# A change to a kernel

A Trainium2 kernel in raw Bass. Each change is traced through the code before it is run; then its result is given, and at the end why.

## The inputs

The reference program's inputs, by name, type and shape:

~~~text
x: float32 [50000, 128]
src: int32 [25000]
dst: int32 [25000]
edge_attr_32: float32 [25000, 32]
L0_gnn_W1: float32 [128, 256]
L0_gnn_b1: float32 [256]
L0_gnn_Wf1: float32 [256, 256]
L0_gnn_bf1: float32 [256]
L0_gnn_Wf2: float32 [256, 256]
L0_gnn_bf2: float32 [256]
L0_gnn_W2: float32 [256, 128]
L0_gnn_b2: float32 [128]
L1_gnn_Wq: float32 [128, 128]
L1_gnn_bq: float32 [128]
L1_gnn_Wk: float32 [128, 128]
L1_gnn_bk: float32 [128]
L1_gnn_Wv: float32 [128, 128]
L1_gnn_bv: float32 [128]
L1_gnn_We: float32 [32, 128]
L1_gnn_Wskip: float32 [128, 128]
L1_gnn_bskip: float32 [128]
L1_gnn_W1: float32 [128, 128]
L1_gnn_b1: float32 [128]
L1_gnn_W2: float32 [128, 128]
L1_gnn_b2: float32 [128]
~~~

## The kernel

This version passes the check below. Parts that the changes do not touch are left out, as marked.

~~~python
import concourse.bass as bass
from concourse import mybir
F32 = mybir.dt.float32
F32R = mybir.dt.float32r
F16 = mybir.dt.float16
I32 = mybir.dt.int32
ALU = mybir.AluOpType
ACT = mybir.ActivationFunctionType
AX = mybir.AxisListType
P = 128
NODES, EDGES = 50000, 25000
D, H2 = 128, 256
HEADS, HC, ED = 4, 32, 32
TE = -(-EDGES // P)
TL = -(-(-(-NODES // P) - TE) // 8) * 8
TN = TE + TL
SLOTS, NPAD = TE * P, TN * P
# ... lines 18 to 23 left out
def skewed(eng, count, steps, ring=4, unrolled=False):
    most = max(lag for lag, _ in steps)
    head = -(-(most + ring) // ring) * ring
    turns = (count - head) // ring
    def turn(t, residue):
        for lag, body in steps:
            j = t - lag
            if not isinstance(j, int) or 0 <= j < count:
                body(j, (residue - lag) % ring)
    if unrolled or turns < 1:
        for t in range(count + most):
            turn(t, t % ring)
        return
    for t in range(head):
        turn(t, t % ring)
    end = head + ring * turns
    with eng.Fori(head, end - ring + 1, ring) as i:
        for c in range(ring):
            turn(i + c, c)
    for t in range(end, count + most):
        turn(t, t % ring)
# ... lines 45 to 52 left out
class Counts:
    def __init__(self):
        self.total = {}
    def phase(self, count, rates, ring=4):
        return Phase(self, count, rates, ring)
class Phase:
    def __init__(self, counts, count, rates, ring):
        self.counts, self.count, self.ring = counts, count, ring
        self.rate = {name: n for name, n in rates.items() if n}
        self.base = dict(counts.total)
# ... lines 63 to 69 left out
    def at(self, name, j, n=None):
        rate = self.rate[name]
        return j * rate + (self.base.get(name, 0) + (rate if n is None else n))
# ... lines 73 to 75 left out
    def end(self, name):
# ... lines 77 to 81 left out
def staggered(eng, blocks, size, early, steps, unrolled=False):
    def there(b, q):
        return not isinstance(b, int) or (0 <= b < blocks if early[q] else 0 < b <= blocks)
    def turn(b, odd, q):
# ... lines 86 to 94 left out
    end = 4 if unrolled else 4 + (blocks - 4) // 2 * 2
# ... lines 96 to 105 left out
class StaggerPhase:
    def __init__(self, counts, blocks, early, rates):
        self.base, self.rates, self.blocks, self.early = dict(counts.total), rates, blocks, early
        for name, r in rates.items():
            counts.total[name] = counts.total.get(name, 0) + blocks * sum(r)
    def at(self, name, b, q, n=None):
        r = self.rates[name]
        own = r[q] if n is None else n
        late = sum(x for x, e in zip(r, self.early) if not e)
        if isinstance(b, int) and b == 0:
            return self.base.get(name, 0) + sum(x for x, e in zip(r[:q], self.early) if e) + own
        if isinstance(b, int) and b == self.blocks:
            before = sum(x for x, e in zip(r[:q], self.early) if not e)
        else:
            before = sum(r[:q])
        return b * sum(r) + (self.base.get(name, 0) - late + before + own)
# ... lines 122 to 134 left out
    def end(self, name):
        return self.base.get(name, 0) + self.blocks * sum(self.rates[name])
def gnn_kernel(nc, a, out):
    tensors = {}
    def sb(name, shape, dt=F32):
        return nc.alloc_sbuf_tensor(name, list(shape), dt)
    def dram(name, shape, dt=F32):
        return nc.dram_tensor(name, list(shape), dt, kind="Internal").ap()
# ... lines 143 to 146 left out
    S = Sems()
    counts = Counts()
    pos_tab = dram("pos_tab", [NPAD, 2], I32)
    own_tab = dram("own_tab", [NPAD + LATE * P, 2], I32)
    xl_tab = dram("xl_tab", [NPAD, D])
    sum_tab = dram("sum_tab", [TE, P, P])
    deg_tab = dram("deg_tab", [3, SLOTS])
    z_tab = [dram(f"z{i}_tab", [NPAD, H2]) for i in range(4)]
    t_tab = [dram(f"t{i}_tab", [NPAD, H2]) for i in range(4)]
# ... lines 156 to 161 stand in the diff
    ident = sb("ident", [P, P])
    lead = sb("lead", [P, TE])
    carry = sb("carry", [P, TE])
# ... lines 165 to 171 stand in the diff
        tensors[name + "_w"] = sb(name + "_w", [P, ks, width])
    for name, width in (("b1", H2), ("bf1", H2), ("bf2", H2), ("b2", D)):
        tensors[name] = sb(name, [P, width])
    bf2_rows = sb("bf2_rows", [P, H2], F32R)
    psum = [nc.alloc_psum_tensor(f"bank{i}", [P, 512], F32) for i in range(8)]
    from contextlib import ExitStack
    m = dict(locals(), **tensors)
    with ExitStack() as passing:
        def early(name, shape, dt=F32):
            m[name] = passing.enter_context(nc.sbuf_tensor(name, list(shape), dt))
        early("own_key", [P, TE], I32)
# ... lines 183 to 190 stand in the diff
        early("ones_r", [P, P], F32R)
        early("bf2_parts", [P, H2], F32R)
        prepare(nc, a, S, counts, m)
        local_pass(nc, a, S, counts, m)
    with nc.sbuf_tensor("sums_all", [P, TE, P], F32) as sums_all:
        m["sums_all"] = sums_all
        coupled_stages(nc, a, S, counts, m)
        attention(nc, a, S, counts, m)
    return m
def prepare(nc, a, S, counts, m):
    ident, lead, carry, psum = m["ident"], m["lead"], m["carry"], m["psum"]
    from contextlib import ExitStack
    ctx = ExitStack()
# ... lines 204 to 210 stand in the diff
        next_f = sb("next_f", [P, TE])
        dst_hi = sb("dst_hi", [P, TE])
        dst_lo = sb("dst_lo", [P, TE])
# ... lines 214 to 220 left out
        odd_i = sb("odd_i", [P, TN], I32)
        odd_f = sb("odd_f", [P, TN])
        row_f = sb("row_f", [P, TN])
        ones = sb("ones", [P, P])
# ... lines 225 to 257 left out
        pos_rows = sb("pos_rows", [Q, 4, P, 2], I32)
        own_rows = sb("own_rows", [Q, 4, P, 2], I32)
        late_rows = sb("late_rows", [Q, 2, P, 2], I32)
        hot_deg, hot_tile, hot_part = psum[0], psum[1], psum[2]
        turns = TE // 4
        ph = counts.phase(turns, {"hot": 4, "hot_lead": 4, "counted": 4}, ring=2)
        NV = [0]
        with nc.Block() as block:
            @block.sync
            def _(sp):
# ... lines 268 to 275 stand in the diff
                               allow_small_or_imprecise_dtypes=True).then_inc(S["masks"], 1)
                nc.gpsimd.iota(pair_of[:].rearrange("p (j i) -> p j i", i=2), [[1, TE // 2], [0, 2]], base=0,
                               channel_multiplier=0, allow_small_or_imprecise_dtypes=True)
                nc.gpsimd.iota(row_of[:].rearrange("p (j i) -> p j i", i=2), [[0, TE // 2], [1, 2]], base=0,
                               channel_multiplier=2, allow_small_or_imprecise_dtypes=True)
# ... lines 281 to 296 stand in the diff
                for k in range(4):
                    last = nc.gpsimd.iota(own_rows[:, k, :, 1], [[1, P]], base=k * Q * P, channel_multiplier=P)
                last.then_inc(S["masks"], 1)
            @block.vector
            def _(dve):
                def link(ins):
                    NV[0] += 1
# ... lines 304 to 310 stand in the diff
                link(v.tensor_copy(next_f[:], next_i[:]))
                v.tensor_tensor(lead[:], dst_f[:], next_f[:], ALU.not_equal)
                link(v.tensor_copy(dst_hi[:], part_i[:]))
                v.tensor_copy(cols_h[:], cols[:])
                link(v.tensor_scalar(part_i[:], dst_i[:], P - 1, None, ALU.bitwise_and))
                v.tensor_copy(dst_lo[:], part_i[:])
                v.tensor_tensor(lead_tile[:], lead[:], pair_of[:], ALU.mult)
                v.tensor_tensor(lead_part[:], lead[:], row_of[:], ALU.mult)
                v.tensor_scalar(follow[:], lead[:], -1.0, 1.0, ALU.mult, ALU.add)
                link(v.memset(carry[:], 0.0))
                link(v.tensor_tensor(carry[:, 1:TE], dst_f[:, 1:TE], dst_f[:, 0:TE - 1], ALU.is_equal))
                cv = carry[:].rearrange("p (t i) -> p t i", i=2)
                link(v.tensor_scalar(cv[:, :, 0], cv[:, :, 0], ident[:, 0:1], None, ALU.mult))
                link(v.tensor_scalar(cv[:, :, 1], cv[:, :, 1], ident[:, P - 1:P], None, ALU.mult))
# ... lines 325 to 359 left out
        with nc.Block() as block:
            @block.vector
            def _(dve):
                v = nc.vector
                def link(ins):
                    NV[0] += 1
                    ins.then_inc(S["linked"], 1)
                    dve.wait_ge(S["linked"], NV[0])
                v.tensor_scalar(alone[:], hot_deg[:, 0:TN], 0.0, None, ALU.is_equal).then_inc(S["ranks"], 1)
# ... lines 369 to 434 left out
            def _(act):
# ... lines 436 to 438 left out
                nc.scalar.activation(found_turned[:, 0, :], psum[4][0:Q, :], ACT.Copy).then_inc(S["root"], 1)
# ... lines 440 to 445 left out
            def _(pool):
                g = nc.gpsimd
                n = [0]
                def link(ins):
                    n[0] += 1
                    ins.then_inc(S["keys_linked"], 1)
# ... lines 452 to 473 left out
            def _(pe):
# ... lines 475 to 481 left out
                def turned(bank, k, source, name):
                    nc.tensor.transpose(bank[0:Q, k * P:(k + 1) * P], source, ident[:]).then_inc(S[name], 1)
# ... lines 484 to 496 left out
                for n, bank in enumerate((psum[4], psum[0])):
                    for k in range(4):
                        pe.wait_ge(S["ranks"], 6 + 2 * k + 1 + n)
                        turned(bank, k, found[:, n, k * Q:(k + 1) * Q], "pos_turned")
# ... lines 501 to 508 left out
                for k in range(2):
                    turned(psum[1], k, late[:, k * Q:(k + 1) * Q], "pos_turned")
                pe.wait_ge(S["keys_linked"], 13)
                for k in range(4):
                    turned(psum[5], k, node_dinv[:, k * Q:(k + 1) * Q], "pos_turned")
# ... lines 514 to 526 stand in the diff
    def at(index):
        return bass.IndirectOffsetOnAxis(ap=index, axis=0)
    def find_own(t):
        pool.indirect_dma_start(out=three[:, t, 1:3], out_offset=None, in_=m["own_tab"],
                                in_offset=at(key[:, t:t + 1])).then_inc(S[f"own_found{t % 4}"], 16)
    for t in range(3):
        find_own(t)
        yield
    for t in range(TE):
        if t + 3 < TE:
            find_own(t + 3)
            yield
        pool.wait_ge(S[f"own_found{t % 4}"], 16 * (t // 4 + 1))
        pool.indirect_dma_start(out=m["pos_tab"], in_=three[:, t, 0:2], in_offset=None, out_offset=at(three[:, t, 2:3])
                                ).then_inc(S["placed"], 16)
        yield
# ... lines 543 to 545 left out
        pool.indirect_dma_start(out=xo[:, n % 4, t % 2, :], out_offset=None, in_=a["x"], in_offset=at(three[:, t, 2:3])
                                ).then_inc(S[f"xo_in{n % 4}"], 16)
        yield
    g.tensor_copy(m["dinv"][:], three[:, :, 1].bitcast(F32))
    g.tensor_copy(m["node_of"][:, 0:TE], three[:, :, 2])
    pool.wait_ge(S["placed"], 16 * TE)
    for t in range(TE):
# ... lines 553 to 559 stand in the diff
    with nc.sbuf_tensor("b_rest", [P, H2], F32) as b_rest, nc.sbuf_tensor("not_one", [P, 1], F32) as not_one:
        with nc.Block() as block:
            @block.sync
            def _(sp):
                for n, (name, ks, width, key) in enumerate(parts):
# ... lines 565 to 571 left out
            def _(act):
                act.wait_ge(S["weights_in"], 64)
                for n, (name, ks, width, _) in enumerate(parts):
                    last = nc.scalar.activation(m[name + "_hi"][:, 0:ks, :], m[name + "_w"][:], ACT.Copy)
                last.then_inc(S["w_hi"], 1)
                act.wait_ge(S["biases_in"], 64)
                nc.scalar.activation(m["bf2_parts"][:], m["bf2"][:], ACT.Copy).then_inc(S["b_hi"], 1)
# ... lines 579 to 583 left out
                nc.vector.tensor_scalar(not_one[:], m["ident"][:, 1:2], -1.0, 1.0, ALU.mult, ALU.add)
# ... lines 585 to 592 left out
                nc.vector.tensor_scalar(b_rest[:], b_rest[:], m["ident"][:, 1:2], None, ALU.mult
                                        ).then_inc(S["b_split"], 1)
# ... lines 595 to 601 left out
    n, last = 0, None
# ... lines 603 to 607 left out
        last = nc.tensor.matmul(out, bias[0][:], bias[1][:], start=False, stop=True)
# ... lines 609 to 611 left out
        last = nc.tensor.matmul(out, x(k), w[:, k, :], start=(k == 0), stop=(k == ks - 1 and not bias))
    if bias:
        last = nc.tensor.matmul(out, bias[0], bias[1], start=False, stop=True)
    return last
def local_pass(nc, a, S, counts, m):
    from contextlib import ExitStack
    ctx = ExitStack()
    def sb(name, shape, dt=F32):
        return ctx.enter_context(nc.sbuf_tensor(name, list(shape), dt))
    G, C = 4, 10
    R = 2 * G
    Q = G * C
    blocks = TL // (2 * G)
    kind = ["first"] + ["mid", "end"] * 4 + ["last"]
    early = [q % 2 == 0 for q in range(Q)]
    layer = [q // R + (0 if q % 2 == 0 else C // 2) for q in range(Q)]
    group = [q % R // 2 for q in range(Q)]
    psum, ident = m["psum"], m["ident"]
    v = nc.vector
    split_weights(nc, a, S, m)
    with ctx:
# ... lines 633 to 646 left out
        rows_f = rows_i[:].bitcast(F32)
        built = sb("lbuilt", [P, 2, 2, P])
# ... lines 649 to 673 left out
        ph = StaggerPhase(counts, blocks, early, rates)
        turns_of = [len(range(odd, blocks, 2)) for odd in range(2)]
        base = dict(counts.total)
# ... lines 677 to 705 left out
        with nc.Block() as block:
            @block.gpsimd
            def _(pool):
                tables = edge_tables(nc, a, S, m, pool, xo)
                def gather_x(b, q, odd):
# ... lines 711 to 717 left out
                    for i in range(2):
                        t = (b * G + group[q]) * 2 + i
                        pool.indirect_dma_start(
                            out=x_in[:, h, i, :], out_offset=None, in_=a["x"],
                            in_offset=bass.IndirectOffsetOnAxis(ap=m["local_node"][:, t:t + 1], axis=0)
                        ).then_inc(S[f"gathered{h}"], 16)
# ... lines 724 to 745 left out
            def _(sp):
                def keep(b, q, odd):
# ... lines 748 to 750 left out
                    sp.wait_ge(S[f"gathered{h}"], landed(f"gathered{h}", b, odd, 2, 2))
# ... lines 752 to 763 left out
                def store(b, q, odd):
# ... lines 765 to 787 left out
                def store_sums(b, q, odd):
# ... lines 789 to 792 left out
                    sp.dma_start(m["sum_tab"][n * 2:(n + 1) * 2, :, :].rearrange("t p f -> p t f"),
                                 built[:, n % 2, :, :]).then_inc(S[f"s_out{n % 2}"], 16)
                staggered(sp, blocks, Q, early,
                          [(0, load_rows), (3, load_again), (5, keep), (16, store), (17, store_own), (18, store_sums)],
                          unrolled=True)
# ... lines 798 to 801 left out
                for odd in range(2):
                    for g in range(G):
                        h = odd * G + g
                        sp.wait_ge(S[f"stored{h}"], counts.total[f"stored{h}"])
                        sp.wait_ge(S[f"stored_too{h}"], counts.total[f"stored_too{h}"])
            @block.tensor
            def _(pe):
                def turn(b, q, odd):
                    c, h = layer[q], odd * G + group[q]
                    if c == 0:
                        pe.wait_ge(S[f"gathered{h}"], landed(f"gathered{h}", block_of(b, q), odd, 2, 2))
# ... lines 813 to 822 left out
                    last.then_inc(S["turned"], 1)
                def multiply(b, q, odd):
# ... lines 825 to 841 left out
            def _(act):
                def high(b, q, odd):
                    n = H2 if layer[q] == 0 else 2 * H2
                    k = bank(b, q)
                    act.wait_ge(S["turned"], ph.at("turned", b, q))
# ... lines 847 to 849 left out
                    nc.scalar.activation(x_hi[:, k].rearrange("p k n -> p (k n)")[:, 0:n], psum[k][:, 0:n],
                                         ACT.Copy).then_inc(S["high"], 1)
# ... lines 852 to 864 left out
                def scale(b, q, odd):
# ... lines 866 to 869 left out
                    for i in range(2):
                        last = nc.scalar.activation(target[c][:, h, i, :], target[c][:, h, i, :], ACT.Copy,
                                                    scale=inv[:, h, i:i + 1])
# ... lines 873 to 884 left out
            def _(dve):
# ... lines 886 to 921 left out
                def take(b, q, odd):
# ... lines 923 to 958 left out
                def build(b, q, odd):
# ... lines 960 to 965 left out
                    if k == 0:
                        dve.wait_ge(S[f"s_rows{s}"], b * 32 + 16 * (n // 2 + 1))
                        v.tensor_copy(rows_f[:, s, :], rows_i[:, s, :]).then_inc(S["s_built"], 1)
                        return
                    if k == 2:
                        dve.wait_ge(S["s_built"], b * 8 + 2 * n + 1)
# ... lines 972 to 980 stand in the diff
def coupled_stages(nc, a, S, counts, m):
    from contextlib import ExitStack
    ctx = ExitStack()
    def sb(name, shape, dt=F32):
        t = ctx.enter_context(nc.sbuf_tensor(name, list(shape), dt))
        m[name] = t
        return t
# ... lines 988 to 1017 left out
def coupled_stage(nc, S, counts, m, kind, r, source, target, others):
    first, mid, end, final = (kind == k for k in ("first", "mid", "end", "last"))
    normed = first or mid
    rooted = normed or final
    pairs = TE // 2
# ... lines 1023 to 1026 left out
    v, psum, ident = nc.vector, m["psum"], m["ident"]
    own, rows, sums, y, u, rest = (m[n] for n in ("c_own", "c_rows", "sums_all", "y", "c_u", "c_rest"))
# ... lines 1029 to 1038 left out
    ph = counts.phase(pairs, {
        "gathered*": 32, "own_in*": 16, "sums_in*": 16 if first else 0, "degs_in*": 16 if by_pe else 0,
        "rest_begun": 1 if begun else 0, "others_in*": 16 * len(others), "scaled": 2 if first else 0, "carried": 2, "summed": 2,
        "own_scaled": 1 if first else 0, "u_set": 1, "turned": 1, "copied": 1,
        "product": 1, "taken": 1, "rest_set": n_rest, "squared": 1 if normed else 0,
        "chain": 2 if final else 0, "clamped": 1 if rooted else 0,
# ... lines 1045 to 1056 left out
    with nc.Block() as block:
        @block.sync
        def _(sp):
            def load(j, s):
                if past(j, 4):
                    sp.wait_ge(S["u_set"], ph.at("u_set", j - 4))
                if first:
# ... lines 1064 to 1066 left out
                    sp.dma_start(runs(own[:, s, :, :], D), tiles(m["xo_tab"], j, D)).then_inc(S[f"own_in{s}"], 16)
                else:
                    sp.dma_start(runs(own[:, s, :, :], H2), tiles(source, j, H2)).then_inc(S[f"own_in{s}"], 16)
# ... lines 1070 to 1083 left out
            if turned_degs:
                sp.wait_ge(S["degs_split"], 2)
                for n, part in enumerate((deg_hi, deg_hi, deg_lo)):
                    for k, tiles_ in enumerate((P, TE - P)):
# ... lines 1088 to 1091 left out
        def _(pool):
            def gather(j, s):
                if past(j, 4):
                    pool_wait(pool, S["summed"], ph.at("summed", j - 4), S["apart"])
                for i in range(2):
                    t = j * 2 + i
                    pool.indirect_dma_start(
                        out=rows[:, s, i, 0:win], out_offset=None, in_=source,
# ... lines 1100 to 1110 stand in the diff
                                        ).then_inc(S["inverted"], 1)
# ... lines 1112 to 1122 stand in the diff
                if rooted and j >= 8:
                    invert(j - 8, j % 4)
        @block.tensor
        def _(pe):
            def add_up(i):
                def step(j, s):
# ... lines 1129 to 1134 left out
                    nc.tensor.matmul(psum[s % 2][:, i * win:(i + 1) * win],
                                     sums[:, j * 2 + i, :],
                                     rows[:, s, i, 0:win], start=True, stop=True).then_inc(S["summed"], 1)
                return step
            def turn(j, s):
                pe.wait_ge(S["u_set"], ph.at("u_set", j))
                if past(j, 2):
                    pe.wait_ge(S["copied"], ph.at("copied", j - 2))
# ... lines 1143 to 1146 left out
                last.then_inc(S["turned"], 1)
            def multiply(i):
                def step(j, s):
                    if i == 0:
                        pe.wait_ge(S["copied"], ph.at("copied", j))
# ... lines 1152 to 1166 left out
            skewed(pe, pairs, [(0, add_up(0)), (2, turn), (3, multiply(0)), (0, add_up(1)), (3, multiply(1))],
                   unrolled=True)
        @block.scalar
        def _(act):
            n = ks * H2
            def copy(j, s):
                act.wait_ge(S["turned"], ph.at("turned", j))
                if past(j, 2):
                    act.wait_ge(S["product"], ph.at("product", j - 2))
                nc.scalar.activation(xt[:, s % 2].rearrange("p k n -> p (k n)")[:, 0:n], psum[2 + s % 2][:, 0:n],
                                     ACT.Copy).then_inc(S["copied"], 1)
            def scale_own(j, s):
                act.wait_ge(S[f"own_in{s}"], ph.ring_at("own_in", j, s))
                if past(j, 2):
                    act.wait_ge(S["turned"], ph.at("turned", j - 2))
                for i in range(2):
                    last = nc.scalar.activation(u[:, s % 2, i, 0:D], own[:, s, i, 0:D], ACT.Copy,
                                                scale=dinv[:, bass.ds(j * 2 + i, 1)])
# ... lines 1185 to 1191 left out
            def scale(j, s):
# ... lines 1193 to 1196 left out
            def square(j, s):
# ... lines 1198 to 1202 left out
                for i in range(2):
                    last = nc.scalar.activation(m["c_squares"][:, i, :], y[:, s, i, :], ACT.Square,
                                                scale=m["c_root_deg"][:, bass.ds(j * 2 + i, 1)],
                                                accum_out=ss[:, s, i:i + 1])
                last.then_inc(S["squared"], 1)
            def begin_rest(j, s):
# ... lines 1209 to 1211 left out
                nc.scalar.activation(rest[:, s % 2, :, :], zs[len(others) - 1][:, s, :, :], ACT.Copy,
                                     scale=1.5 if r == 0 else -1 / 3).then_inc(S["rest_begun"], 1)
            def store(j, s):
# ... lines 1215 to 1237 left out
        def _(dve):
# ... lines 1239 to 1252 left out
            def carry_on(i):
                p0 = (0, 96)[i]
                def step(j, s):
                    if i == 0:
                        dve.wait_ge(S[f"gathered{s}"], ph.ring_at("gathered", j, s))
# ... lines 1258 to 1278 left out
            def add_own(j, s):
                dve.wait_ge(S["summed"], ph.at("summed", j))
                dve.wait_ge(S[f"own_in{s}"], ph.ring_at("own_in", j, s))
                if past(j, 2):
                    dve.wait_ge(S["turned"], ph.at("turned", j - 2))
# ... lines 1284 to 1291 left out
            def add_rest(j, s):
                dve.wait_ge(S[f"others_in{s}"], ph.ring_at("others_in", j, s))
                count = [0]
                def rest_step(ins):
                    count[0] += 1
                    ins.then_inc(S["rest_set"], 1)
# ... lines 1298 to 1320 left out
            def take(j, s):
# ... lines 1322 to 1376 left out
def attention(nc, a, S, counts, m):
    from contextlib import ExitStack
    ctx = ExitStack()
    def sb(name, shape, dt=F32):
        t = ctx.enter_context(nc.sbuf_tensor(name, list(shape), dt))
        m[name] = t
        return t
    with ctx:
# ... lines 1385 to 1393 left out
        scores(nc, a, S, counts, m)
        shares_and_finish(nc, a, S, counts, m)
def scores(nc, a, S, counts, m):
    from contextlib import ExitStack
    ctx = ExitStack()
    def sb(name, shape, dt=F32):
# ... lines 1400 to 1412 stand in the diff
        w_edge = sb("a_w_edge", [K, 3 * D])
        w_edge_most = sb("a_w_edge_most", [K, 3 * D])
        w_edge_hi = sb("a_w_edge_hi", [K, 3 * D], F32R)
# ... lines 1416 to 1427 left out
        with nc.Block() as block:
            @block.sync
            def _(sp):
                for n, key in enumerate(("Wk", "Wv", "Wq")):
# ... lines 1432 to 1437 left out
                for n, key in enumerate(("bk", "bv", "bq")):
                    sp.dma_start(w_edge[3 * ED:K, n * D:(n + 1) * D], a["L1_gnn_" + key].partition_broadcast(2)
                                 ).then_inc(S["a_weights"], 16)
                for name, key in (("w_skip", "Wskip"), ("w_up", "W1"), ("w_down", "W2")):
# ... lines 1442 to 1457 stand in the diff
            @block.gpsimd
            def _(pool):
                nc.gpsimd.memset(m["neg_half"][:], -0.5).then_inc(S["a_constants"], 1)
                def gather(j, s):
# ... lines 1462 to 1475 stand in the diff
            def _(pe):
                pe.wait_ge(S["a_split"], 5)
                def turn(j, s):
# ... lines 1479 to 1486 stand in the diff
                    pe.wait_ge(S["edge_low"], ph.at("edge_low", j))
                    if past(j, 2):
                        pe.wait_ge(S["values"], ph.at("values", j - 2))
                        pe.wait_ge(S["weighed"], ph.at("weighed", j - 2))
                    for i in range(2):
# ... lines 1492 to 1496 left out
                                             start=False, stop=False)
                        for n, (x, w) in enumerate(((x_hi, w_hi), (x_hi, w_lo), (x_lo, w_hi))):
# ... lines 1499 to 1505 stand in the diff
                    act.wait_ge(S["turned"], ph.at("turned", j))
                    if past(j, 2):
                        act.wait_ge(S["product"], ph.at("product", j - 2))
# ... lines 1509 to 1514 stand in the diff
                def take(j, s):
                    act.wait_ge(S["product"], ph.at("product", j))
                    if past(j, 4):
                        act.wait_ge(S[f"stored{s}"], ph.ring_at("stored", j, s, back=1))
                    for i in range(2):
                        last = nc.scalar.activation(values[:, s, i, :], psum[2 + 2 * (s % 2) + i][:, D:2 * D], ACT.Copy)
                    last.then_inc(S["values"], 1)
                    if past(j, 2):
                        act.wait_ge(S["weighed"], ph.at("weighed", j - 2))
                    for i in range(2):
# ... lines 1525 to 1534 stand in the diff
                v.tensor_reduce(is_rest[:], ident[:, 2 * ED:3 * ED], AX.X, ALU.add).then_inc(S["a_split"], 1)
# ... lines 1536 to 1541 stand in the diff
                                    ident[3 * ED:K, :].unsqueeze(1).to_broadcast([2, 2, P]), 0.0, 1.0,
                                    ALU.mult, ALU.add)
                dve.wait_ge(S["a_weights"], 288)
                dve.wait_ge(S["a_high"], 2)
                dve.wait_ge(S["a_split"], 3)
                v.tensor_tensor(w_lo[:], m["w_kvq"][:], w_hi[:].bitcast(F32), ALU.subtract)
                v.tensor_tensor(w_edge_lo[:], w_edge[:], w_edge_hi[:].bitcast(F32), ALU.subtract)
                v.tensor_scalar(w_edge_most[:], w_edge_hi[:].bitcast(F32), not_rest[0:K, :], None, ALU.mult
                                ).then_inc(S["a_split"], 1)
                dve.wait_ge(S["a_split"], 4)
                v.scalar_tensor_tensor(w_edge_parts[:], w_edge_lo[:], is_rest[0:K, :], w_edge_most[:], ALU.mult, ALU.add
                                       ).then_inc(S["a_split"], 1)
                def low(j, s):
                    dve.wait_ge(S["copied"], ph.at("copied", j))
                    v.tensor_tensor(x_lo[:, s % 2, :], psum[s % 2][:], x_hi[:, s % 2, :].bitcast(F32), ALU.subtract
                                    ).then_inc(S["low"], 1)
                def edge_low(j, s):
                    dve.wait_ge(S["edge_high"], ph.at("edge_high", j))
# ... lines 1560 to 1578 left out
        for start, which, body in steps:
# ... lines 1580 to 1587 left out
def shares_and_finish(nc, a, S, counts, m):
    from contextlib import ExitStack
    ctx = ExitStack()
    def sb(name, shape, dt=F32):
        return ctx.enter_context(nc.sbuf_tensor(name, list(shape), dt))
    far, pairs, half = TL // 2, TE // 2, TE // 2
# ... lines 1594 to 1609 left out
    v, psum, ident = nc.vector, m["psum"], m["ident"]
# ... lines 1611 to 1614 left out
    ph = counts.phase(pairs, {"own_in*": 16, "weighed": 1, "carried": 2, "summed": 2,
                              "den": 3, "shared": 1})
# ... lines 1617 to 1622 left out
    with ctx:
# ... lines 1624 to 1626 left out
        ends = sb("r_ends", [P, w])
# ... lines 1628 to 1631 left out
        row = sb("r_row", [2, P])
# ... lines 1633 to 1638 left out
        rows = sb("w_rows", [P, 4, 2, wide])
# ... lines 1640 to 1645 left out
        up = sb("fl_up", [P, 2, 2 * P])
        down = sb("fl_down", [P, 2, 2 * P])
# ... lines 1648 to 1653 left out
        with nc.Block() as block:
            @block.sync
            def _(sp):
# ... lines 1657 to 1669 left out
                def row_move(d):
                    def step(_):
                        sp.wait_ge(S["r_ready"], 2 + 3 * d)
                        for n in range(2):
                            sp.dma_start(row0[0:1, n, 0:P], row[n:n + 1, :]).then_inc(S["r_moved"], 16)
# ... lines 1675 to 1682 left out
                def load(j):
# ... lines 1684 to 1686 left out
                    sp.dma_start(run(v_in[:, s, :, :]), pair_rows(m["v_tab"], j)
                                 ).then_inc(S[f"own_in{s}"], 16)
                def far_load(j):
                    s = j % 4
                    if j >= 4:
                        sp.wait_ge(S["turned"], fp.at("turned", j - 4))
                    sp.dma_start(run(x_in[:, s, :, :]), pair_rows(m["x1_tab"], order[j])).then_inc(S[f"far_in{s}"], 16)
# ... lines 1694 to 1703 left out
            def _(pool):
# ... lines 1705 to 1715 left out
                def scatter(j):
                    pool.wait_ge(S["done"], fp.at("done", j))
                    for i in range(2):
                        t = 2 * order[j] + i
                        pool.indirect_dma_start(
                            out=m["out"], in_=y[:, j % 4, i, :], in_offset=None,
                            out_offset=bass.IndirectOffsetOnAxis(ap=m["node_of"][:, t:t + 1], axis=0),
                            bounds_check=NODES - 1, oob_is_err=False).then_inc(S[f"scattered{j % 4}"], 16)
# ... lines 1724 to 1727 left out
            def _(pe):
# ... lines 1729 to 1734 left out
                def pair_turn(d):
                    def step(_):
                        pe.wait_ge(S["r_ready"], 1 + 3 * d)
                        nc.tensor.transpose(psum[0][0:2, 0:P], pair[:], ident[:]).then_inc(S["r_turned"], 1)
                    return step
                def side_turn(d):
                    def step(_):
                        pe.wait_ge(S["r_ready"], 3 + 3 * d)
                        nc.tensor.transpose(psum[1][:, 0:1], row0[0:1, 2, 0:P], ident[0:1, 0:1]).then_inc(S["r_turned"], 1)
# ... lines 1744 to 1753 left out
                def add_up(i):
                    def step(j):
# ... lines 1756 to 1760 left out
                        nc.tensor.matmul(psum[s % 2][:, i * wide:(i + 1) * wide], m["sums_all"][:, j * 2 + i, :],
                                         rows[:, s, i, :], start=True, stop=True).then_inc(S["summed"], 1)
                    return step
                def turn(j):
                    s = j % 4
                    pe.wait_ge(S[f"far_in{s}"], fp.ring_at("far_in", j, s))
                    if j >= 1:
                        pe.wait_ge(S["copied"], fp.at("copied", j - 1))
# ... lines 1769 to 1771 left out
                    last.then_inc(S["turned"], 1)
                def skip_(j):
                    pe.wait_ge(S["copied"], fp.at("copied", j))
# ... lines 1775 to 1785 left out
                def up_(j):
# ... lines 1787 to 1789 left out
                    nc.tensor.matmul(psum[4][:, 0:2 * P], m["w_up"][:], skip[:, j % 4, :], start=True, stop=True
                                     ).then_inc(S["up"], 1)
                def down_(j):
# ... lines 1793 to 1795 left out
                    nc.tensor.matmul(psum[5][:, 0:2 * P], m["w_down"][:], up[:, j % 2, :], start=True, stop=True
                                     ).then_inc(S["down"], 1)
# ... lines 1798 to 1810 left out
            def _(act):
# ... lines 1812 to 1819 left out
                def copy(j):
# ... lines 1821 to 1846 left out
            def _(dve):
# ... lines 1848 to 1996 left out
                def scale(j):
# ... lines 1998 to 2009 left out
def kernel(**inputs):
# ... lines 2011 to 2018 left out
    src, dst = np.asarray(inputs["src"]), np.asarray(inputs["dst"])
# ... lines 2020 to 2040 left out
~~~

## The check

Each version is built for the chip and then run in the instruction-level simulator with its race detector on. The run must end, and the outputs must be finite and agree with the reference within bounds. A version can fail by a data race, a semaphore race, a deadlock, NaN or inf, wrong values, a read of memory that it has not written, or a refusal by the build. The simulator fills memory that was never written with NaN and refuses most reads of bytes that still belong to an earlier tile. The race detector takes semaphore waits and drains, with what follows from them, as order. Queue order serves between TensorE's matmuls and transposes, except in the row-tile case below; on another engine it does not order a compute instruction's write after an earlier compute instruction's read, whatever the distance. It also counts as data races, when nothing orders them, two engines on one PSUM bank and 32-partition quadrant, reads included; two matmuls from different row tiles of one tiling mode into one bank and quadrant; and two Pool instructions in which different Q7 cores both read or both write the same 16 partitions, the cores being counted from each operand's start partition. A wait on an engine's compute instruction covers its earlier compute instructions. Most reads of SBUF or PSUM bytes last written under another tensor's name are refused, padding included.

## Change 1, to the kernel above

~~~diff
--- before.py
+++ after.py
@@ -156,6 +156,7 @@
     xf_tab = dram("xf_tab", [NPAD, H2])
     x1_tab = dram("x1_tab", [NPAD, D])
     v_tab = dram("v_tab", [SLOTS, D])
+    last_tab = dram("last_tab", [TE // 2, 2, D])
     alpha_line = dram("alpha_line", [HEADS, SLOTS])
     max_line = dram("max_line", [HEADS, SLOTS])
     xo_tab = dram("xo_tab", [SLOTS, D])
@@ -165,7 +166,8 @@
     src_i = sb("src_i", [P, TE], I32)
     dst_i = sb("dst_i", [P, TE], I32)
     src_pair = sb("src_pair", [P, TE, 2], I32)
-    dst_pair = sb("dst_pair", [P, TE, 2], I32)
+    last_dst = sb("last_dst", [P, 2], I32)
+    last_pos = sb("last_pos", [P, 2, 2], I32)
     dinv = sb("dinv", [P, TE])
     node_of = sb("node_of", [P, TN], I32)
     for name, ks, width in (("w1", 1, H2), ("wf1", 2, H2), ("wf2", 2, H2), ("w2", 2, D)):
@@ -183,8 +185,6 @@
         early("own_three", [P, TE, 3], I32)
         early("local_node", [P, TL], I32)
         early("dst_f", [P, TE])
-        early("up", [P, P])
-        early("down", [P, P])
         for name, ks, width in (("w1", 1, H2), ("wf1", 2, H2), ("wf2", 2, H2), ("w2", 2, D)):
             early(name + "_hi", [P, ks, width], F32R)
             early(name + "_lo", [P, ks, width], F32R)
@@ -204,7 +204,7 @@
     def sb(name, shape, dt=F32):
         return ctx.enter_context(nc.sbuf_tensor(name, list(shape), dt))
     with ctx:
-        src_i, dst_i, dst_f, up, down, own_three = (m[n] for n in ("src_i", "dst_i", "dst_f", "up", "down", "own_three"))
+        src_i, dst_i, dst_f, own_three = (m[n] for n in ("src_i", "dst_i", "dst_f", "own_three"))
         Q = QUARTER
         next_i = sb("next_i", [P, TE], I32)
         part_i = sb("part_i", [P, TE], I32)
@@ -268,8 +268,14 @@
                 sp.dma_start(dst_i[:], a["dst"]).then_inc(S["edges_in"], 16)
                 sp.dma_start(next_i[:], a["dst_next"]).then_inc(S["edges_in"], 16)
                 sp.dma_start(src_i[:], a["src"]).then_inc(S["edges_in"], 16)
+                sp.wait_ge(S["filled"], 1)
+                for i, row in enumerate((P - 1, 0)):
+                    sp.dma_start(m["last_dst"][0:TE // 2, i:i + 1],
+                                 a["dst"][row:row + 1, :].rearrange("o (j i) -> i j o", i=2)[i],
+                                 allow_slow_non_contiguous=True).then_inc(S["edges_in"], 16)
             @block.gpsimd
             def _(pool):
+                nc.gpsimd.memset(m["last_dst"][:], 0).then_inc(S["filled"], 1)
                 nc.gpsimd.memset(ones[:], 1.0).then_inc(S["filled"], 1)
                 nc.gpsimd.memset(ident[:], 0.0).then_inc(S["filled"], 1)
                 nc.gpsimd.iota(cols[:], [[1, TN]], base=0, channel_multiplier=0,
@@ -281,16 +287,12 @@
                 nc.gpsimd.iota(part[:], [[0, 1]], base=0, channel_multiplier=1,
                                allow_small_or_imprecise_dtypes=True).then_inc(S["masks"], 1)
                 nc.gpsimd.memset(zeros[:], 0.0).then_inc(S["masks"], 1)
-                pool.wait_ge(S["filled"], 2)
+                pool.wait_ge(S["filled"], 3)
                 nc.gpsimd.affine_select(ident[:], ident[:], [[-1, P]], ALU.not_equal, 1.0, base=0,
-                                        channel_multiplier=1).then_inc(S["masks"], 1)
-                nc.gpsimd.affine_select(up[:], ones[:], [[1, P]], ALU.is_ge, 0.0, base=0,
-                                        channel_multiplier=-1).then_inc(S["masks"], 1)
-                nc.gpsimd.affine_select(down[:], ones[:], [[-1, P]], ALU.is_ge, 0.0, base=0,
                                         channel_multiplier=1).then_inc(S["masks"], 1)
                 nc.gpsimd.affine_select(above[:], ones[:], [[1, P]], ALU.is_ge, 0.0, base=-1,
                                         channel_multiplier=-1).then_inc(S["masks"], 1)
-                nc.gpsimd.memset(m["dst_pair"][:], 0)
+                nc.gpsimd.memset(m["last_pos"][:], 0)
                 nc.gpsimd.memset(late_rows[:, :, :, 0].bitcast(F32), 1.0)
                 nc.gpsimd.iota(own_three[:, :, 0].rearrange("p (j i) -> p j i", i=2), [[2 * P, TE // 2], [1, 2]], base=0,
                                channel_multiplier=2)
@@ -304,7 +306,7 @@
                     ins.then_inc(S["linked"], 1)
                     dve.wait_ge(S["linked"], NV[0])
                 dve.wait_ge(S["edges_in"], 48)
-                dve.wait_ge(S["masks"], 7)
+                dve.wait_ge(S["masks"], 5)
                 v = nc.vector
                 v.tensor_copy(dst_f[:], dst_i[:])
                 v.tensor_scalar(part_i[:], dst_i[:], 7, None, ALU.logical_shift_right)
@@ -514,13 +516,13 @@
             @block.sync
             def _(sp):
                 sp.wait_ge(S["rows_set"], 3)
-                sp.wait_ge(S["masks"], 8)
+                sp.wait_ge(S["masks"], 6)
                 for table, rows in ((m["pos_tab"], pos_rows), (m["own_tab"][0:NPAD, :], own_rows)):
                     sp.dma_start(table.rearrange("(k h l) o -> h k (l o)", k=4, h=Q),
                                  rows[:].rearrange("h k l o -> h k (l o)")).then_inc(S["edges_in"], 16)
                 sp.dma_start(m["own_tab"][NPAD:NPAD + LATE * P, :].rearrange("(k h l) o -> h k (l o)", k=2, h=Q),
                              late_rows[:].rearrange("h k l o -> h k (l o)")).then_inc(S["edges_in"], 16)
-                sp.wait_ge(S["edges_in"], 96)
+                sp.wait_ge(S["edges_in"], 128)
 def edge_tables(nc, a, S, m, pool, xo):
     g = nc.gpsimd
     key, three = m["own_key"], m["own_three"]
@@ -553,7 +555,12 @@
         pool.indirect_dma_start(out=m["src_pair"][:, t, :], out_offset=None, in_=m["pos_tab"],
                                 in_offset=at(m["src_i"][:, t:t + 1])).then_inc(S["placed"], 16)
         yield
-    pool.wait_ge(S["placed"], 32 * TE)
+    for i in range(2):
+        pool.indirect_dma_start(out=m["last_pos"][:, i, :], out_offset=None, in_=m["pos_tab"],
+                                in_offset=at(m["last_dst"][:, i:i + 1]), bounds_check=NPAD - 1, oob_is_err=False
+                                ).then_inc(S["placed"], 16)
+        yield
+    pool.wait_ge(S["placed"], 32 * TE + 32)
 def split_weights(nc, a, S, m):
     parts = [("w1", 1, H2, "L0_gnn_W1"), ("wf1", 2, H2, "L0_gnn_Wf1"), ("wf2", 2, H2, "L0_gnn_Wf2"),
              ("w2", 2, D, "L0_gnn_W2")]
@@ -972,9 +979,8 @@
                         if not isinstance(b, int) or 4 * b + n >= 2:
                             dve.wait_ge(S[f"s_out{s}"], b * 32 + 16 * (n // 2))
                     i = k // 2 - 1
-                    ins = v.scalar_tensor_tensor(built[:, s, i, :], rows_f[:, s, i * P:(i + 1) * P],
-                                                 m["dst_f"][:, bass.ds(b * 8 + (n * 2 + i), 1)],
-                                                 m[("up", "down")[i % 2]][:], ALU.is_equal, ALU.mult)
+                    ins = v.tensor_scalar(built[:, s, i, :], rows_f[:, s, i * P:(i + 1) * P],
+                                          m["dst_f"][:, bass.ds(b * 8 + (n * 2 + i), 1)], None, ALU.is_equal)
                     if k == 4:
                         ins.then_inc(S["s_built"], 1)
                 staggered(dve, blocks, Q, early, [(6, normalise), (1, low), (3, add_rest), (3, take), (0, build)])
@@ -1100,11 +1106,6 @@
                         in_offset=bass.IndirectOffsetOnAxis(ap=m["src_i"][:, t:t + 1] if first
                                                               else m["src_pair"][:, t, 0:1], axis=0)
                     ).then_inc(S[f"gathered{s}"], 16)
-                for t in found_here.get(j, ()):
-                    pool.indirect_dma_start(
-                        out=m["dst_pair"][:, t, :], out_offset=None, in_=m["pos_tab"],
-                        in_offset=bass.IndirectOffsetOnAxis(ap=m["dst_i"][:, t:t + 1], axis=0),
-                        bounds_check=NPAD - 1, oob_is_err=False).then_inc(S["dst_found"], 16)
             def invert(j, s):
                 pool_wait(pool, S["clamped"], ph.at("clamped", j), S["apart"])
                 nc.gpsimd.tensor_tensor(inv[:, s, :], ss[:, s, :], m["c_neg_half"][:], ALU.pow
@@ -1112,11 +1113,6 @@
             if first:
                 nc.gpsimd.memset(m["c_neg_half"][:], -0.5).then_inc(S["c_constants"], 1)
                 pool.wait_ge(S["c_constants"], 1)
-            found_here = {}
-            if end and r in (1, 2):
-                found_here = {j: [(r - 1) * (pairs // 2) + j // 2] for j in range(1, pairs, 2)}
-            elif end and r == 3:
-                found_here = {j: [pairs + j] for j in range(pairs)}
             for j in range(pairs + (8 if rooted else 0)):
                 if j < pairs:
                     gather(j, j % 4)
@@ -1400,13 +1396,16 @@
         return ctx.enter_context(nc.sbuf_tensor(name, list(shape), dt))
     pairs = TE // 2
     v, psum, ident = nc.vector, m["psum"], m["ident"]
-    ph = counts.phase(pairs, {"gathered*": 64, "own_in*": 48, "turned": 1, "copied": 1,
+    ph = counts.phase(pairs, {"gathered*": 32, "own_in*": 112, "turned": 1, "copied": 1,
                               "product": 1, "query": 1, "values": 1, "weighed": 1, "alpha": 1, "stored*": 16,
                               "low": 1, "edge_high": 1, "edge_low": 1})
     def past(j, n):
         return not isinstance(j, int) or j >= n
     with ctx:
-        rows = sb("a_rows", [P, 4, 4, D])
+        rows = sb("a_rows", [P, 4, 2, D])
+        ends = sb("a_ends", [P, 4, 2, D])
+        last_rows = sb("a_last_rows", [P, 2, D])
+        told = sb("a_told", [P, TE])
         K = 3 * ED + 2
         edge = sb("a_edge", [3 * ED, 4, 2 * P])
         edge_parts = sb("a_edge_parts", [K, 4, 2 * P], F32R)
@@ -1442,16 +1441,27 @@
                     sp.dma_start(m[name][:], a["L1_gnn_" + key]).then_inc(S["a_weights"], 16)
                 for name, key in (("b_skip", "bskip"), ("b_up", "b1"), ("b_down", "b2")):
                     sp.dma_start(m[name][:], a["L1_gnn_" + key].unsqueeze(1)).then_inc(S["a_weights"], 16)
+                sp.wait_ge(S["last_found"], 32)
+                sp.dma_start(m["last_tab"], last_rows[0:pairs, :, :]).then_inc(S["last_out"], 16)
+                sp.wait_ge(S["last_out"], 16)
                 def load(j, s):
                     if past(j, 4):
                         sp.wait_ge(S["edge_low"], ph.at("edge_low", j - 4))
+                        sp.wait_ge(S["turned"], ph.at("turned", j - 4))
+                    own = m["x1_tab"].rearrange("(j p i) c -> i p j c", p=P, i=2)
+                    for i, (rows_, row) in enumerate(((slice(0, P - 1), P - 1), (slice(1, P), 0))):
+                        sp.dma_start(ends[rows_, s, i:i + 1, :], own[i][rows_, bass.ds(j, 1), :]
+                                     ).then_inc(S[f"own_in{s}"], 16)
+                        sp.dma_start(ends[row:row + 1, s, i:i + 1, :],
+                                     m["last_tab"].rearrange("j i c -> i j c")[i:i + 1, bass.ds(j, 1), :]
+                                     ).then_inc(S[f"own_in{s}"], 16)
                     for part in range(3):
                         sp.dma_start(edge[part * ED:(part + 1) * ED, s, :],
                                      a["edge_attr"][0:ED, bass.ds(j * (2 * P), 2 * P)]).then_inc(S[f"own_in{s}"], 16)
                 def store(j, s):
                     sp.wait_ge(S["values"], ph.at("values", j))
                     sp.dma_start(pair_rows(m["v_tab"], j), run(values[:, s, :, :])).then_inc(S[f"stored{s}"], 16)
-                skewed(sp, pairs, [(0, load), (5, store)])
+                skewed(sp, pairs, [(0, load), (5, store)], unrolled=True)
                 for s in range(4):
                     sp.wait_ge(S[f"stored{s}"], ph.ring_end("stored", s))
                 sp.wait_ge(S["a_weights"], 288)
@@ -1462,14 +1472,17 @@
                     if past(j, 4):
                         pool_wait(pool, S["turned"], ph.at("turned", j - 4), S["apart"])
                         pool_wait(pool, S[f"gathered{s}"], ph.ring_at("gathered", j, s, back=1), S["apart"])
-                    for n, which in enumerate((m["src_pair"], m["dst_pair"])):
-                        for i in range(2):
-                            t = j * 2 + i
-                            pool.indirect_dma_start(
-                                out=rows[:, s, n * 2 + i, :], out_offset=None, in_=m["x1_tab"],
-                                in_offset=bass.IndirectOffsetOnAxis(ap=which[:, t, 0:1], axis=0)
-                            ).then_inc(S[f"gathered{s}"], 16)
-                pool.wait_ge(S["dst_found"], 16 * TE)
+                    for i in range(2):
+                        t = j * 2 + i
+                        pool.indirect_dma_start(
+                            out=rows[:, s, i, :], out_offset=None, in_=m["x1_tab"],
+                            in_offset=bass.IndirectOffsetOnAxis(ap=m["src_pair"][:, t, 0:1], axis=0)
+                        ).then_inc(S[f"gathered{s}"], 16)
+                for i in range(2):
+                    pool.indirect_dma_start(
+                        out=last_rows[:, i, :], out_offset=None, in_=m["x1_tab"],
+                        in_offset=bass.IndirectOffsetOnAxis(ap=m["last_pos"][:, i, 0:1], axis=0)
+                    ).then_inc(S["last_found"], 16)
                 for j in range(pairs):
                     gather(j, j % 4)
             @block.tensor
@@ -1479,8 +1492,12 @@
                     pe.wait_ge(S[f"gathered{s}"], ph.ring_at("gathered", j, s))
                     if past(j, 2):
                         pe.wait_ge(S["low"], ph.at("low", j - 2))
-                    for i in range(4):
-                        last = nc.tensor.transpose(psum[s % 2][:, i * P:(i + 1) * P], rows[:, s, i, :], ident[:])
+                    for i in range(2):
+                        nc.tensor.transpose(psum[s % 2][:, i * P:(i + 1) * P], rows[:, s, i, :], ident[:])
+                    pe.wait_ge(S["edge_high"], ph.at("edge_high", j))
+                    for i in range(2):
+                        last = nc.tensor.matmul(psum[s % 2][:, (2 + i) * P:(3 + i) * P], ends[:, s, i, :],
+                                                m["sums_all"][:, j * 2 + i, :], start=True, stop=True)
                     last.then_inc(S["turned"], 1)
                 def multiply(j, s):
                     pe.wait_ge(S["low"], ph.at("low", j))
@@ -1499,7 +1516,7 @@
                             last = nc.tensor.matmul(bank[:, 2 * D:3 * D], x[:, s % 2, (2 + i) * P:(3 + i) * P],
                                                     w[:, 2 * D:3 * D], start=False, stop=(n == 2))
                     last.then_inc(S["product"], 1)
-                skewed(pe, pairs, [(0, turn), (1, multiply)])
+                skewed(pe, pairs, [(0, turn), (1, multiply)], unrolled=True)
             @block.scalar
             def _(act):
                 def copy(j, s):
@@ -1509,6 +1526,9 @@
                     nc.scalar.activation(x_hi[:, s % 2, :], psum[s % 2][:], ACT.Copy).then_inc(S["copied"], 1)
                 def edge_high(j, s):
                     act.wait_ge(S[f"own_in{s}"], ph.ring_at("own_in", j, s))
+                    for i in range(2):
+                        nc.scalar.activation(ends[:, s, i, :], ends[:, s, i, :], ACT.Copy,
+                                             scale=told[:, bass.ds(j * 2 + i, 1)])
                     if past(j, 4):
                         act.wait_ge(S["product"], ph.at("product", j - 4))
                     nc.scalar.activation(edge_parts[0:3 * ED, s, :], edge[:, s, :], ACT.Copy).then_inc(S["edge_high"], 1)
@@ -1525,10 +1545,11 @@
                         last = nc.scalar.activation(query[:, s % 2, i, :], psum[2 + 2 * (s % 2) + i][:, 2 * D:3 * D],
                                                     ACT.Copy, scale=HC ** -0.5)
                     last.then_inc(S["query"], 1)
+                act.wait_ge(S["a_split"], 3)
                 act.wait_ge(S["a_weights"], 288)
                 nc.scalar.activation(w_hi[:], m["w_kvq"][:], ACT.Copy).then_inc(S["a_high"], 1)
                 nc.scalar.activation(w_edge_hi[:], w_edge[:], ACT.Copy).then_inc(S["a_high"], 1)
-                skewed(act, pairs, [(0, edge_high), (0, copy), (1, take)])
+                skewed(act, pairs, [(0, edge_high), (1, copy), (2, take)])
             @block.vector
             def _(dve):
                 v.memset(w_edge[0:3 * ED, 2 * D:3 * D], 0.0).then_inc(S["a_zeros"], 1)
@@ -1536,6 +1557,10 @@
                 dve.wait_ge(S["a_split"], 1)
                 v.tensor_tensor(is_rest[:], is_rest[:], ident[:, K - 1:K], ALU.add).then_inc(S["a_split"], 1)
                 dve.wait_ge(S["a_split"], 2)
+                for i, row in enumerate((P - 1, 0)):
+                    v.tensor_scalar(told[:].rearrange("p (j i) -> p j i", i=2)[:, :, i],
+                                    m["lead"][:].rearrange("p (j i) -> p j i", i=2)[:, :, i],
+                                    ident[:, row:row + 1], None, ALU.max)
                 v.tensor_scalar(not_rest[:], is_rest[:], -1.0, 1.0, ALU.mult, ALU.add).then_inc(S["a_split"], 1)
                 for s in range(4):
                     v.tensor_scalar(edge_parts[3 * ED:K, s, :].rearrange("p (i c) -> p i c", c=P),
~~~

### Trace

1. The diff, in order.
 - New DRAM `last_tab` [98, 2, 128]; `dst_pair` gives way to `last_dst` [P, 2] and `last_pos` [P, 2, 2]; `up` and `down` go.
 - `prepare`: SP gains a wait on `filled` and two DMAs into `last_dst`, each adding 16 to `edges_in`; Pool gains a memset, `filled` 2 to 3, `masks` 7 to 5 and 8 to 6; the last `edges_in` wait goes 96 to 128.
 - `edge_tables`: two gathers into `last_pos`, `placed` grows by 32.
 - `build`: the triangular mask is dropped.
 - `coupled_stage`: `dst_pair` gathers and `dst_found` go.
 - `scores`: `ends`, `last_rows`, `told`; `gathered` 32 and `own_in` 112; matmuls with `sums_all` replace two transposes; activations scale `ends`; pipeline lags change.

2. Sizes. TE = ceil(25000/128) = 196, so 98 pairs; `last_dst[0:98, i:i+1]` is [98, 1], and `"o (j i) -> i j o"` indexed by i is also [98, 1]. In `scores`, `rows` falls from 8192 to 4096 bytes per partition; `ends` adds 4096, `last_rows` 1024, `told` 784, while `dst_pair` frees 1568. Growth is small.

3. Pool's constants. The first `filled` increment is now the `last_dst` memset, so SP at `filled` >= 1 is ordered after it. ident and ones are covered by `filled` >= 3. `masks` loses exactly the increments of `up` and `down`, and both waits fall by two.

4. `edges_in` in the first block. SP issues `dst_i`, `next_i`, `src_i`, 16 each: 48. Before the change, nothing else raised it in that block, so `dve.wait_ge(S["edges_in"], 48)` required the full total. Now two more DMAs follow, total 80. What holds them back? Only `sp.wait_ge(S["filled"], 1)`, met by Pool's first memset, which has no relation to the three loads landing. No `edges_in` wait stands before the new DMAs.
 Can 48 be reached without all of `src_i` or `dst_i`? The new DMAs move 98 four-byte elements each, while `dst_i` moves 128 x 196 words. The Trainium skill's page "DMA: Bandwidth & Descriptors" says completion is not FIFO per issuing engine, and that two DMAs in flight sharing a semaphore can fill each other's count. For example, next_i 16 + src_i 16 + last_dst column 0 16 = 48 with `dst_i` unfinished. The DVE would then run `v.tensor_copy(dst_f[:], dst_i[:])`. The wait can be met by different increments, and the DVE does nothing that the new DMAs wait for. This does not close.

5. The later `edges_in` wait: 5 DMAs plus 3 table DMAs = 8 x 16 = 128. That is the full total and is unambiguous.

6. `edge_tables`: at the end `placed` has 196 + 196 + 2 DMAs, 32·196 + 32. `last_pos` was memset to zero, so out-of-bounds keys have valid contents; `last_dst` rows 98..127 are 0, a valid index for their gather. All are written before use.

7. Does dropping the mask change used values? Even tiles summed f >= p, odd tiles f <= p. At the last row of a destination (`lead`) the masked sum equals the whole in-tile sum. The carrying row (127 for even, 0 for odd) likewise holds the whole sum of its destination. Other rows differ; the printed lines show `lead` choosing the real positions. The omitted lines that treat non-lead rows settle no more here.

8. Attention values. `told` = max(lead, ident row 127 or 0). Each destination in a tile then has one told row: its lead, or the end row when it continues. That end row is replaced from `last_tab`. The unmasked equality matrix hands the row to every edge of that destination, as intended.

9. `own_in` per slot: 4 `ends` DMAs + 3 edge DMAs = 7 x 16 = 112. Slot s is refilled only after `turned` j-4 and `edge_low` j-4. For j = 0 to 3 there is no wait and no earlier user. `ends` rows 0..126 plus 127 (even), and 1..127 plus 0 (odd), cover all 128 without overlap.

10. `ends` is scaled in place by ScalarE, and the third activation increments `edge_high`, whose completion covers the two earlier. PE waits for it. `told` is written before the `not_rest` instruction that makes `a_split` 3, and ScalarE waits for 3. `last_tab` is read by SP only after `last_out` >= 16, and written only after `last_found` >= 32.

11. Cycle hunt at j = 5: turn(5) needs edge_high(5), which needs product(1), long issued. ScalarE order is edge_high(5), copy(4), take(3); copy(4) needs turned(4) and product(2); take(3) needs product(3), from PE turn 4, which follows turn(4). multiply(4) needs low(4), from copied(4). No cycle. At the tail, turn(97) needs edge_high(97), which runs before copy(96). In the bank, the fp32 matmuls with start=True clear bits of the whole bank, but no group there accumulates, so nothing is lost.

12. Weighing. The attention rewrite shows no fault in the printed lines. The unordered increments of step 4 come in the very first block, on every schedule: `edges_in` >= 48 no longer names the three loads. The same lapse also leaves the DVE's read of `dst_i` unordered with its DMA, but the root is the ambiguous wait, so a semaphore race is the forecast, with a data race second.

Verdict before the run: it fails with a semaphore race (chance of passing: 8 in 100).

### Result

The version failed with a semaphore race.

~~~text
SemaphoreRace: DVE (I-83) waits for semaphore $100 edges_in >= 48, which can be met by SP (I-52) (incremented it to 16), SP (I-53) (incremented it to 32), SP (I-54) (incremented it to 48) and also by SP (I-54) (incremented it to 48), SP (I-56) (incremented it to 64), SP (I-57) (incremented it to 80): on hardware the wait may pass after either.
~~~

## Trying a fix

Step 4 found it: the wait for 48 passes after I-52, I-53, I-54 or, as the message lists, after I-54, I-56, I-57, the last two being `last_dst` DMAs. A repair can order their increments after the first three; a wait on SP does so and keeps every count.

~~~diff
--- before.py
+++ after.py
@@ -269,4 +269,5 @@
                 sp.dma_start(next_i[:], a["dst_next"]).then_inc(S["edges_in"], 16)
                 sp.dma_start(src_i[:], a["src"]).then_inc(S["edges_in"], 16)
+                sp.wait_ge(S["edges_in"], 48)
                 sp.wait_ge(S["filled"], 1)
                 for i, row in enumerate((P - 1, 0)):
~~~

Both `last_dst` DMAs now issue only after `edges_in` has reached 48, so their increments follow all those that the DVE's wait counts. The total stays 128, and no new cycle arises, because the three loads wait for nothing printed. The open risk is a second fault hidden behind this first one, in the unmasked sums or the new `scores` pipeline; the printed waits and counts there agree. Chance of passing: 77 in 100.

The patched version passed the check.

The run confirms that the added wait cures the race: both `last_dst` DMAs now issue after the three loads have landed, and the DVE's wait for 48 has one meaning. The patched version was not run on a chip. It gives up the overlap of the two small loads with the three edge loads, which a semaphore of their own would keep. The feared second fault did not show, and no other printed place needs the same repair.

## Why change 1 failed

The deciding rule comes from the Trainium skill's page "DMA: Bandwidth & Descriptors": DMAs in flight that share a semaphore can fill each other's count. Before the change 48 was the full total in flight. An uncounted increment is safe once it is ordered after the wait or after the increments that the wait counted. A chip would be exposed too: `v.tensor_copy(dst_f[:], dst_i[:])` could read stale words. Whether it would on a given run is not known.

The trace in hindsight. The forecast was right, and step 4 decided it. Step 5's count of 128 = 8 x 16 holds for the failing version and is unchanged in the patched version.

Step 7 left the non-lead rows to left-out lines; the patched version keeps that dropped mask, so the pass clears it for this check. The pass also agrees with steps 8 to 11 in the simulator. The data race on `dst_i` that step 12 ranked second has the same root, and the check reports none in the patched version.

To carry over. When a change adds DMAs to a semaphore that another engine already waits on, check that each new increment is counted by that wait, or is ordered after the wait or after the increments that it counts, and not only that the final total was updated. In the patched version the new DMAs may still be in flight when the DVE passes its wait, and that is safe, because they follow the three counted loads.
